# A change to a kernel

A Trainium2 kernel in Tile for eight cores. Each change is traced through the code before it is run; then its result is given, and at the end why.

## The inputs

From the reference program:

~~~python
kernel_name = 'mk_prb_d1_jaxref_r8_f80d06'
~~~

The reference program's inputs, by name, type and shape, before any split over the cores:

~~~text
L0_attn_x: bfloat16 [2, 1024, 128]
L0_attn_Wsq: bfloat16 [128, 128]
L0_attn_bsq: bfloat16 [128]
L0_attn_Wsk: bfloat16 [128, 128]
L0_attn_bsk: bfloat16 [128]
L0_attn_Wsv: bfloat16 [128, 128]
L0_attn_bsv: bfloat16 [128]
L0_attn_Wg: bfloat16 [16, 128]
L0_attn_bg: bfloat16 [16]
L0_attn_Wq: bfloat16 [128, 128]
L0_attn_bq: bfloat16 [128]
L0_attn_Wk: bfloat16 [128, 128]
L0_attn_bk: bfloat16 [128]
L0_attn_Wv: bfloat16 [128, 128]
L0_attn_bv: bfloat16 [128]
L0_attn_Wo: bfloat16 [128, 128]
L0_attn_bo: bfloat16 [128]
L0_attn_temp: bfloat16 [1, 16, 1, 1]
L0_ffn_ln1_w: bfloat16 [4, 128]
L0_ffn_ln2_w: bfloat16 [4, 128]
L0_ffn_wq: bfloat16 [4, 128, 1024]
L0_ffn_wk: bfloat16 [4, 128, 256]
L0_ffn_wv: bfloat16 [4, 128, 256]
L0_ffn_wo: bfloat16 [4, 1024, 128]
L0_ffn_wr: bfloat16 [4, 128, 8]
L0_ffn_wg: bfloat16 [4, 8, 128, 256]
L0_ffn_wu: bfloat16 [4, 8, 128, 256]
L0_ffn_wd: bfloat16 [4, 8, 256, 128]
~~~

## The kernel

This version passes the check below.

~~~python
import numpy as np
import concourse.bass as bass
from concourse import mybir
AF = mybir.ActivationFunctionType
ALU = mybir.AluOpType
BF = mybir.dt.bfloat16
F32 = mybir.dt.float32
F16 = mybir.dt.float16
U32 = mybir.dt.uint32
PSUM = bass.MemoryType.PSUM
GROUP = [list(range(8))]
L = 4
IMG = [[7], [6], [5, 1], [4, 0], [3, 2]]
def input_shard_spec():
    c8 = ("core_a", "core_b", "hbm")
    return {
        "L0_attn_Wsq": (c8, None), "L0_attn_Wsk": (c8, None), "L0_attn_Wsv": (c8, None),
        "L0_attn_bsq": (c8,), "L0_attn_bsk": (c8,), "L0_attn_bsv": (c8,),
        "L0_attn_Wg": (c8, None), "L0_attn_bg": (c8,),
    }
INV = [1065353216, 1061157137, 1058010522, 1054337179, 1050798235, 1047712803, 1043732615, 1040747895,
       1036831949, 1033475085, 1030116802, 1026341397, 1023510243, 1019364175, 1016180025, 1012562930,
       1008981770, 1005959600, 1001931932, 998911607, 995049016, 991652109, 988353832, 984533390,
       981668463, 977573004, 974350870, 970790693, 967166816, 964208661, 960132947, 957076594]
def _tables():
    i = np.arange(128)
    p = np.arange(128)
    d = p % 64
    inv = np.array(INV, np.uint32).view(np.float32)[d % 32]
    sign = np.where(d < 32, -1.0, 1.0)
    rope = np.zeros((8, 128, 2, 128), np.float32)
    mask = np.zeros((8, 128, 128), np.float32)
    for r in range(8):
        pos = (8 * (127 - i) + r).astype(np.float32)
        ang = (pos[None, :] * inv[:, None]).astype(np.float32).astype(np.float64)
        rope[r, :, 0] = np.cos(ang)
        rope[r, :, 1] = np.sin(ang) * sign[:, None]
        for half in range(2):
            for odd in range(2):
                for q in range(32):
                    for key in range(128):
                        rk, ii = key // 16, key % 16 + 16 * odd
                        ok = q < ii or (q == ii and rk <= r)
                        mask[r, half * 64 + odd * 32 + q, key] = 0.0 if ok else -8e9
    idq = np.zeros((128, 2, 4, 32), np.float32)
    for half in range(2):
        for odd in range(2):
            for q in range(32):
                idq[half * 64 + odd * 32 + q, odd, :, q] = 1.0
    selk = np.zeros((16, 128), np.float32)
    selv = np.zeros((16, 128), np.float32)
    selg = np.zeros((2, 128), np.float32)
    selh = np.zeros((128, 16), np.float32)
    for hh in range(2):
        for dd in range(8):
            for e in range(8):
                s = hh * 64 + dd * 8 + e
                selk[hh * 8 + dd, s] = 1
                selv[hh * 8 + e, s] = 1
                selg[hh, s] = 1
                selh[s, hh * 8 + e] = 1
    hmask = np.zeros((128, 4), np.float32)
    for ch in range(128):
        hmask[ch, ch // 8 % 4] = 1
    return rope, mask, idq, selk, selv, selg, selh, hmask
def kernel(tc, ins, outs):
    nc = tc.nc
    out = outs[0]
    A = lambda n: ins["L0_attn_" + n]
    Fw = lambda n: ins["L0_ffn_" + n]
    rope_np, mask_np, idq_np, selk_np, selv_np, selg_np, selh_np, hmask_np = _tables()
    V, S, G, T, SY = nc.vector, nc.scalar, nc.gpsimd, nc.tensor, nc.sync
    with tc.tile_pool(name="cst", bufs=1) as cp, tc.tile_pool(name="wk", bufs=2) as wp, \
            tc.tile_pool(name="ps", bufs=2, space=PSUM) as ps, \
            nc.allow_non_contiguous_dma(reason="strided loads"):
        def const(name, arr, dt=BF):
            t = cp.tile(list(arr.shape), dt, name=name)
            d = nc.inline_tensor(arr.astype(np.float32), name="c_" + name)
            S.dma_start(out=t[:], in_=d[:])
            return t
        def psS():
            return ps.tile([128, 512], F32, name="psS", tag="S", bufs=3)
        def psO():
            return ps.tile([128, 512], F32, name="psO", tag="O", bufs=2)
        def psM():
            return ps.tile([128, 512], F32, name="psM", tag="M", bufs=3)
        pid = SY.partition_id()
        xo = cp.tile([128, 2, 128], BF, name="xo")
        SY.dma_start(out=xo[:], in_=A("x").rearrange("b (i r) c -> r i b c", r=8)[bass.ds(pid, 1)].rearrange("o i b c -> (o i) b c"))
        ident = const("ident", np.eye(128), F32)
        jrev = const("jrev", np.eye(128)[::-1].copy(), F32)
        identb = cp.tile([128, 128], BF, name="identb")
        V.tensor_copy(out=identb[:], in_=ident[:])
        rope_d = nc.inline_tensor(rope_np, name="c_rope")
        mask_d = nc.inline_tensor(mask_np, name="c_mask")
        rope = cp.tile([128, 2, 128], F32, name="rope")
        SY.dma_start(out=rope[:], in_=rope_d[bass.ds(pid, 1)].rearrange("o p t i -> (o p) t i"))
        maskf = cp.tile([128, 128], F32, name="maskf")
        SY.dma_start(out=maskf[:], in_=mask_d[bass.ds(pid, 1)].rearrange("o p k -> (o p) k"))
        maskT = cp.tile([128, 128], BF, name="maskT")
        G.tensor_copy(out=maskT[:], in_=maskf[:])
        ln1 = cp.tile([128, L], BF, name="ln1b")
        ln2 = cp.tile([128, L], BF, name="ln2b")
        SY.dma_start(out=ln1[:], in_=Fw("ln1_w").rearrange("l c -> c l"))
        SY.dma_start(out=ln2[:], in_=Fw("ln2_w").rearrange("l c -> c l"))
        lnf = cp.tile([128, 2, L], F32, name="lnf")
        V.tensor_copy(out=lnf[:, 0], in_=ln1[:])
        V.tensor_copy(out=lnf[:, 1], in_=ln2[:])
        wq, wqr, wk, wkr, wv, wo, wr, wg, wu, wd = ([None] * L for _ in range(10))
        def load_qkv(l):
            wq[l] = cp.tile([128, 2, 4, 2, 2, 32], BF, name=f"wq{l}", tag=f"wq{l % 2}")
            src = Fw("wq")[l].rearrange("c (gp hf m s z) -> c gp hf m s z", gp=2, hf=2, m=4, s=2)
            for gp in range(2):
                for hf in range(2):
                    SY.dma_start(out=wq[l][:, gp, :, hf], in_=src[:, gp, hf])
            wk[l] = cp.tile([128, 2, 2, 2, 32], BF, name=f"wk{l}", tag=f"wk{l % 2}")
            SY.dma_start(out=wk[l][:], in_=Fw("wk")[l].rearrange("c (gp hf s z) -> c gp hf s z", gp=2, hf=2, s=2))
            wv[l] = cp.tile([128, 256], BF, name=f"wv{l}", tag=f"wv{l % 2}")
            SY.dma_start(out=wv[l][:], in_=Fw("wv")[l])
            wqr[l] = cp.tile([128, 2, 4, 2, 2, 32], BF, name=f"wqr{l}", tag=f"wqr{l % 2}")
            wkr[l] = cp.tile([128, 2, 2, 2, 32], BF, name=f"wkr{l}", tag=f"wkr{l % 2}")
            if l == 0:
                for t, r_ in ((wk[l], wkr[l]), (wq[l], wqr[l])):
                    tv = t[:].rearrange("c g h s z -> c (g h) s z") if t is wk[l] else t[:].rearrange("c g m h s z -> c (g m h) s z")
                    rv = r_[:].rearrange("c g h s z -> c (g h) s z") if t is wk[l] else r_[:].rearrange("c g m h s z -> c (g m h) s z")
                    for s in range(2):
                        V.tensor_copy(out=rv[:, :, s], in_=tv[:, :, 1 - s])
            else:
                for s in range(2):
                    SY.dma_start(out=wkr[l][:].rearrange("c g h s z -> c (g h) s z")[:, :, s], in_=wk[l][:].rearrange("c g h s z -> c (g h) s z")[:, :, 1 - s])
                    SY.dma_start(out=wqr[l][:].rearrange("c g m h s z -> c (g m h) s z")[:, :, s], in_=wq[l][:].rearrange("c g m h s z -> c (g m h) s z")[:, :, 1 - s])
        def load_rest(l):
            wo[l] = cp.tile([128, 2, 4, 128], BF, name=f"wo{l}", tag="wo")
            wsrc = Fw("wo")[l].rearrange("(gp hf m d) c -> hf d gp m c", gp=2, hf=2, m=4)
            for hf in range(2):
                for gp in range(2):
                    SY.dma_start(out=wo[l][hf * 64:hf * 64 + 64, gp], in_=wsrc[hf][:, gp])
            wr[l] = wrf[:, l]
            wg[l] = cp.tile([128, 8, 256], BF, name=f"wg{l}", tag="wg")
            wu[l] = cp.tile([128, 8, 256], BF, name=f"wu{l}", tag="wu")
            wd[l] = cp.tile([128, 8, 2, 128], BF, name=f"wd{l}", tag="wd")
            for (t, n) in ((wg, "wg"), (wu, "wu")):
                SY.dma_start(out=t[l][:], in_=Fw(n)[l].rearrange("e c f -> c e f"))
            SY.dma_start(out=wd[l][:], in_=Fw("wd")[l].rearrange("e (f p) c -> p e f c", p=128))
        load_qkv(0)
        wrb = cp.tile([128, L, 8], BF, name="wrb")
        SY.dma_start(out=wrb[:], in_=Fw("wr").rearrange("l c e -> c l e"))
        wrf = cp.tile([128, L, 8], F32, name="wrf")
        G.tensor_copy(out=wrf[:], in_=wrb[:])
        idf = wp.tile([128, 2, 4, 32], F32, name="idf", tag="qs")
        idd = nc.inline_tensor(idq_np, name="c_idq")
        S.dma_start(out=idf[:], in_=idd[:])
        idq = cp.tile([128, 2, 4, 32], BF, name="idq")
        G.tensor_copy(out=idq[:], in_=idf[:])
        nhalf = cp.tile([128, 64], F32, name="nhalf")
        V.memset(nhalf[:], -0.5)
        iota8 = const("iota8", np.tile(np.arange(8), (128, 1)), F32)
        def powrs(dst, src, n):
            G.tensor_tensor(out=dst, in0=src, in1=nhalf[:, :n], op=ALU.pow)
        xn = cp.tile([128, 2, 128], F32, name="xn")
        mv = cp.tile([128, 2, 2], F32, name="mv")
        rs = cp.tile([128, 2], F32, name="rs")
        st = cp.tile([128, 2, 6], F32, name="st")
        for b in range(2):
            V.bn_stats(out=st[:, b], in_=xo[:, b])
            V.bn_aggr(out=mv[:, b], in_=st[:, b])
        ve = cp.tile([128, 2], F32, name="ve")
        V.tensor_scalar(out=ve[:], in0=mv[:, :, 1], scalar1=1e-5, scalar2=None, op0=ALU.add)
        powrs(rs[:], ve[:], 2)
        for b in range(2):
            V.tensor_scalar(out=xn[:, b], in0=xo[:, b], scalar1=mv[:, b, 0:1], scalar2=rs[:, b:b + 1], op0=ALU.subtract, op1=ALU.mult)
        xnT_all = cp.tile([128, 8, 2, 128], BF, name="xnT_all", tag="gall")
        def bcast(dst, src, stream=None, **kw):
            with tc.collective(replica_groups=GROUP, shared_outs=[dst], sems=1, stream=stream) as cc:
                (recv,) = cc.sems
                cc.remote_dma_broadcast_einops(dst, src, remote_sem=recv, **kw)
                cc.wait_inc(recv, 16, acquire=[dst])
        va_own = [cp.tile([128, 2, 4, 65], F16, name=f"va_own{k}") for k in range(2)]
        for k in range(2):
            G.memset(va_own[k][:, 0, :, 64:65], 1.0)
            G.memset(va_own[k][:, 1, :, 64:65], 0.0)
        def hilo(dst_hi, dst_lo, src, scale=None, eng=None):
            if scale is None:
                S.copy(out=dst_hi, in_=src)
                if dst_lo is not None:
                    (eng or V).tensor_tensor(out=dst_lo, in0=src, in1=dst_hi, op=ALU.subtract)
            else:
                S.activation(dst_hi, src, AF.Copy, scale=scale)
                if dst_lo is not None:
                    V.scalar_tensor_tensor(out=dst_lo, in0=src, scalar=scale, in1=dst_hi, op0=ALU.mult, op1=ALU.subtract)
        def rms(x, nm, idt=None):
            ss = wp.tile([128, 1], F32, name="ss" + nm, tag="ss")
            jk = wp.tile([128, 128], F32, name="jk" + nm, tag="jk")
            V.scalar_tensor_tensor(out=jk[:], in0=x, scalar=1.0, in1=x, op0=ALU.mult, op1=ALU.mult, accum_out=ss[:])
            ms = wp.tile([128, 1], F32, name="ms" + nm, tag="ms")
            V.tensor_scalar(out=ms[:], in0=ss[:], scalar1=1.0 / 128, scalar2=1e-5, op0=ALU.mult, op1=ALU.add)
            rr = wp.tile([128, 1], F32, name="rr" + nm, tag="rr")
            powrs(rr[:], ms[:], 1)
            h = wp.tile([128, 128], F32, name="h" + nm, tag="h")
            V.tensor_scalar(out=h[:], in0=x, scalar1=rr[:], scalar2=None, op0=ALU.mult)
            pm = psM()
            yield
            yield
            yield
            if idt is None:
                T.transpose(pm[:, :128], h[:], ident[:])
            else:
                T.matmul(pm[:, :128], h[:], idt[:], start=True, stop=True)
            return pm
        xf = cp.tile([128, 2, 128], F32, name="xf0")
        KTs, VAs, QTs, oTs = {}, {}, {}, {}
        x = [xf[:, 0], xf[:, 1]]
        def project(l, b):
            nh = 2 if l < L - 1 else 1
            pm = yield from (rms(x[b], "1") if l else rms(xn[:, b], "1", jrev))
            yield
            hT = wp.tile([128, 2, 128], F16, name="hT", tag="hT")
            hilo(hT[:, 0], hT[:, 1], pm[:, :128], lnf[:, 0, l:l + 1])
            yield
            KG = cp.tile([128, 8, nh, 2, 128], F16, name=f"KG{l}{b}", tag=f"KG{b}")
            KT = cp.tile([128, 2, 2, 8, 8, 16], F16, name=f"KT{l}{b}", tag=f"KT{b}")
            VA = cp.tile([128, 8, nh, 4, 65], F16, name=f"VA{l}{b}", tag=f"VA{b}")
            QT = cp.tile([128, 2, 2, 4, 4, 32], F16, name=f"QT{l}{b}", tag=f"QT{b}")
            KTs[b], VAs[b], QTs[b] = KT, VA, QT
            kown = wp.tile([128, 2, 2, 128], F16, name="kown", tag="kown")
            kp = psM()
            for gp in range(2):
                for w, z in ((wk, 0), (wkr, 1)):
                    for hl in range(2):
                        T.matmul(kp[:, (gp * 2 + z) * 128:(gp * 2 + z + 1) * 128], w[l][:, gp].rearrange("c h s z -> c (h s z)"), hT[:, hl], start=(hl == 0), stop=(hl == 1))
            tab = rope[:].rearrange("p z i -> p (z i)").unsqueeze(1)
            ktmp = wp.tile([128, 2, 2, 128], F32, name="ktmp", tag="ktmp", bufs=1)
            V.tensor_tensor(out=ktmp[:].rearrange("p g z i -> p g (z i)"), in0=kp[:].rearrange("p (g zi) -> p g zi", g=2), in1=tab.to_broadcast([128, 2, 256]), op=ALU.mult)
            ks = wp.tile([128, 2, 128], F32, name="ks", tag="ks", bufs=1)
            V.tensor_tensor(out=ks[:], in0=ktmp[:, :, 0], in1=ktmp[:, :, 1], op=ALU.add)
            V.tensor_copy(out=kown[:, 0], in_=ks[:])
            if nh == 2:
                V.tensor_tensor(out=kown[:, 1], in0=ks[:], in1=kown[:, 0], op=ALU.subtract)
            bcast(KG[:].rearrange("p r h g i -> p r (h g i)"), kown[:, :nh].rearrange("p h g i -> p (h g i)"), stream=f"k{b}", repeat="R p f -> S p R f")
            vp = psM()
            for hl in range(2):
                T.matmul(vp[:, :256], hT[:, hl], wv[l][:], start=(hl == 0), stop=(hl == 1))
            vo = va_own[b]
            hilo(vo[:, 0, :, 0:64], vo[:, 1, :, 0:64] if nh == 2 else None, vp[:, :256].rearrange("p (g d) -> p g d", g=4))
            bcast(VA[:].rearrange("p j h g d -> p j (h g d)"), vo[:, :nh].rearrange("p h g d -> p (h g d)"), stream=f"v{b}", repeat="R (j ii) f -> S (R ii) j f", sizes={"j": 8, "ii": 16})
            yield
            for gp in range(2):
                for mp in range(2):
                    qp = psM()
                    for m2 in range(2):
                        m = mp * 2 + m2
                        for w, z in ((wq, 0), (wqr, 1)):
                            for hl in range(2):
                                T.matmul(qp[:, (m2 * 2 + z) * 128:(m2 * 2 + z + 1) * 128], w[l][:, gp, m].rearrange("c h s z -> c (h s z)"), hT[:, hl], start=(hl == 0), stop=(hl == 1))
                    qt = wp.tile([128, 2, 2, 128], F32, name="qtmp", tag="qtmp", bufs=2)
                    V.tensor_tensor(out=qt[:].rearrange("p m z i -> p m (z i)"), in0=qp[:].rearrange("p (c zi) -> p c zi", c=2), in1=tab.to_broadcast([128, 2, 256]), op=ALU.mult)
                    qs = wp.tile([128, 2, 4, 32], F32, name="qs", tag="qs", bufs=2)
                    G.tensor_tensor(out=qs[:].rearrange("p m c q -> p m (c q)"), in0=qt[:, :, 0], in1=qt[:, :, 1], op=ALU.add)
                    qr = qs[:].rearrange("p m c q -> p c m q")
                    ms = slice(mp * 2, mp * 2 + 2)
                    S.copy(out=QT[:, 0, gp, :, ms], in_=qr)
                    if nh == 2:
                        V.tensor_tensor(out=QT[:, 1, gp, :, ms], in0=qr, in1=QT[:, 0, gp, :, ms], op=ALU.subtract)
                    yield
            for gp in range(2):
                for hl in range(nh):
                    (V if gp == 0 else G).tensor_copy(out=KT[:, hl, gp], in_=KG[:, :, hl, gp].rearrange("p r (j ii) -> p j r ii", ii=16))
        turn = [0]
        def attend(l, b):
            hp = l < L - 1
            KT, VA, QT = KTs[b], VAs[b], QTs[b]
            oT = wp.tile([128, 2, 2, 4, 4, 32], F16, name="oT", tag="oT", bufs=2)
            oTs[b] = oT
            work = [(gp, im) for gp in range(2) for im in range(5)]
            tiles = {}
            acc = {}
            def scores(gp, im):
                sp = [psS(), psS()]
                off = 0
                for jj in IMG[im]:
                    n = 128 * (jj // 2 + 1)
                    ql = lambda hl, hs: QT[hs, hl, gp, 0:jj // 2 + 1].rearrange("p c m q -> p (c m q)")
                    kl = lambda hl, hs: KT[hs, hl, gp, jj].rearrange("p r ii -> p (r ii)")
                    for pi, (a, c) in enumerate(((0, 0), (1, 0), (0, 1)) if hp else ((0, 0),)):
                        for hf in range(2):
                            hs = slice(hf * 64, hf * 64 + 64)
                            T.matmul(sp[hf][:, off:off + n], kl(a, hs), ql(c, hs), start=(pi == 0), stop=False, skip_group_check=True)
                    for hf in range(2):
                        hs = slice(hf * 64, hf * 64 + 64)
                        T.matmul(sp[hf][:, off + n - 128:off + n], maskT[hs, :], idq[hs, jj % 2].rearrange("p m q -> p (m q)"), start=False, stop=True, skip_group_check=True)
                    off += n
                for hf in range(2):
                    if hp:
                        pt = wp.tile([128, 512], F32, name="pt", tag="pt", bufs=10)
                        S.activation(pt[:], sp[hf][:], AF.Exp, scale=0.125)
                        phi = pt[:].bitcast(BF).rearrange("p (n two) -> p n two", two=2)[:, :, 1]
                        plo = wp.tile([128, 512], BF, name="plo", tag="plo", bufs=10)
                        turn[0] += 1
                        eng = G if turn[0] % 3 == 0 else V
                        eng.tensor_tensor(out=plo[:], in0=pt[:], in1=phi, op=ALU.subtract)
                        tiles[gp, im, hf] = (phi, plo)
                    else:
                        pb = wp.tile([128, 512], BF, name="pb", tag="plo", bufs=10)
                        S.activation(pb[:], sp[hf][:], AF.Exp, scale=0.125)
                        tiles[gp, im, hf] = (pb, None)
            def av(gp, im):
                for hf in range(2):
                    hi, lo = tiles[gp, im, hf]
                    g = 2 * gp + hf
                    first = im == 0
                    if first:
                        acc[hf] = psO()
                    ov = acc[hf][:, :260].rearrange("p (c d) -> p c d", c=4)
                    off = 0
                    for jj in IMG[im]:
                        for c in range(jj // 2 + 1):
                            cs = slice(off + c * 128, off + c * 128 + 128)
                            mms = [(hi[:, cs], 0)]
                            if lo is not None:
                                mms += [(hi[:, cs], 1), (lo[:, cs], 0)]
                            for k, (w, vh) in enumerate(mms):
                                T.matmul(ov[:, c], w, VA[:, jj, vh, g], start=first, stop=(im == 4 and k == len(mms) - 1), skip_group_check=True)
                                first = False
                        off += 128 * (jj // 2 + 1)
                if im == 4:
                    on = wp.tile([128, 4, 2, 64], F32, name="on", tag="on", bufs=2)
                    ons[gp] = on
                    with tc.high_priority():
                        for hf in range(2):
                            ov = acc[hf][:, :260].rearrange("p (c d) -> p c d", c=4)
                            rec = wp.tile([128, 4, 1], F32, name="rec", tag="rec", bufs=4)
                            V.reciprocal(out=rec[:], in_=ov[:, :, 64:65])
                            V.tensor_tensor(out=on[:, :, hf], in0=ov[:, :, 0:64], in1=rec[:].to_broadcast([128, 4, 64]), op=ALU.mult)
            def otr(gp):
                on = ons[gp]
                pm = psS()
                for c in range(4):
                    T.transpose(pm[:, c * 128:(c + 1) * 128], on[:, c].rearrange("p h d -> p (h d)"), ident[:])
                pv = pm[:].rearrange("p (c m q) -> p m c q", c=4, m=4)
                hilo(oT[:, 0, gp], oT[:, 1, gp], pv)
            ons = {}
            lag = 3
            for k in range(len(work) + lag):
                if k < len(work):
                    scores(*work[k])
                    yield
                if k >= lag:
                    if k - lag == 6:
                        otr(0)
                    av(*work[k - lag])
                    yield
            yield
            otr(1)
        def moe(l, b):
            hp = l < L - 1
            oT = oTs[b]
            x1 = wp.tile([128, 128], F32, name="x1", tag="x1", bufs=3)
            pm = psM()
            n = 0
            for hl in range(2):
                for gp in range(2):
                    for m in range(4):
                        T.matmul(pm[:, :128], oT[:, hl, gp, m].rearrange("p c q -> p (c q)"), wo[l][:, gp, m], start=(n == 0), stop=(n == 15))
                        n += 1
            V.tensor_tensor(out=x1[:], in0=pm[:, :128], in1=x[b], op=ALU.add)
            V.tensor_scalar(out=x1[:], in0=x1[:], scalar1=100.0, scalar2=-100.0, op0=ALU.min, op1=ALU.max)
            pm = yield from rms(x1[:], "2")
            h2T = wp.tile([128, 2, 128], F16, name="h2T", tag="h2T")
            hilo(h2T[:, 0], h2T[:, 1] if hp else None, pm[:, :128], lnf[:, 1, l:l + 1])
            h2f = wp.tile([128, 128], F32, name="h2f", tag="h2f")
            V.tensor_scalar(out=h2f[:], in0=pm[:, :128], scalar1=lnf[:, 1, l:l + 1], scalar2=None, op0=ALU.mult)
            yield
            hls = range(2 if hp else 1)
            parts = {}
            def up(e):
                gu = psM()
                for z, w in enumerate((wg, wu)):
                    for f in range(2):
                        for hl in hls:
                            o0 = z * 256 + f * 128
                            T.matmul(gu[:, o0:o0 + 128], w[l][:, e, f * 128:(f + 1) * 128], h2T[:, hl], start=(hl == 0), stop=(hl == hls[-1]))
                tg = wp.tile([128, 256], F32, name="tg", tag="tg", bufs=3)
                S.activation(tg[:], gu[:, 0:256], AF.Tanh, scale=0.5)
                ag = wp.tile([128, 256], F32, name="ag", tag="ag", bufs=3)
                V.scalar_tensor_tensor(out=ag[:], in0=tg[:], scalar=1.0, in1=gu[:, 0:256], op0=ALU.add, op1=ALU.mult)
                if hp:
                    hh = wp.tile([128, 2, 128], F32, name="hh", tag="hh", bufs=5)
                    V.tensor_tensor(out=hh[:].rearrange("p f t -> p (f t)"), in0=ag[:], in1=gu[:, 256:512], op=ALU.mult)
                    hi = hh[:].bitcast(BF).rearrange("p f (n two) -> p f n two", two=2)[:, :, :, 1]
                    hlo = wp.tile([128, 2, 128], BF, name="hlo", tag="hlo", bufs=6)
                    G.tensor_tensor(out=hlo[:], in0=hh[:], in1=hi, op=ALU.subtract)
                    parts[e] = (hi, hlo)
                else:
                    hb = wp.tile([128, 2, 128], BF, name="hb", tag="hlo", bufs=6)
                    V.tensor_tensor(out=hb[:].rearrange("p f t -> p (f t)"), in0=ag[:], in1=gu[:, 256:512], op=ALU.mult)
                    parts[e] = (hb,)
            up(0)
            lg = wp.tile([128, 8], F32, name="lg", tag="lg")
            pm = psM()
            T.matmul(pm[:, :8], h2f[:], wr[l], start=True, stop=True)
            V.tensor_copy(out=lg[:], in_=pm[:, :8])
            mx = wp.tile([128, 8], F32, name="mx", tag="mx")
            ix = wp.tile([128, 8], U32, name="ix", tag="ix")
            V.max(out=mx[:], in_=lg[:])
            V.max_index(out=ix[:], in_max=mx[:], in_values=lg[:])
            ixf = wp.tile([128, 2], F32, name="ixf", tag="ixf")
            V.tensor_copy(out=ixf[:], in_=ix[:, 0:2])
            dl = wp.tile([128, 1], F32, name="dl", tag="dl")
            V.tensor_tensor(out=dl[:], in0=mx[:, 0:1], in1=mx[:, 1:2], op=ALU.subtract)
            th = wp.tile([128, 1], F32, name="th", tag="th")
            S.activation(th[:], dl[:], AF.Tanh, scale=0.5)
            w12 = wp.tile([128, 2], F32, name="w12", tag="w12")
            V.tensor_scalar(out=w12[:, 0:1], in0=th[:], scalar1=0.25, scalar2=0.25, op0=ALU.mult, op1=ALU.add)
            V.tensor_scalar(out=w12[:, 1:2], in0=th[:], scalar1=-0.25, scalar2=0.25, op0=ALU.mult, op1=ALU.add)
            cb = wp.tile([128, 2, 8], F32, name="cb", tag="cb")
            for k in range(2):
                V.tensor_scalar(out=cb[:, k], in0=iota8[:], scalar1=ixf[:, k:k + 1], scalar2=w12[:, k:k + 1], op0=ALU.is_equal, op1=ALU.mult)
            comb = wp.tile([128, 8], F32, name="comb", tag="comb")
            V.tensor_tensor(out=comb[:], in0=cb[:, 0], in1=cb[:, 1], op=ALU.add)
            prev = x1
            def down(es):
                nonlocal prev
                dp = psM()
                for k, e in enumerate(es):
                    n = 0
                    for part in parts[e]:
                        for f in range(2):
                            T.matmul(dp[:, k * 128:(k + 1) * 128], part[:, f], wd[l][:, e, f], start=(n == 0), stop=(n == 2 * len(parts[e]) - 1))
                            n += 1
                for k, e in enumerate(es):
                    nx = wp.tile([128, 128], F32, name="acc", tag="acc", bufs=4)
                    V.scalar_tensor_tensor(out=nx[:], in0=dp[:, k * 128:(k + 1) * 128], scalar=comb[:, e:e + 1], in1=prev[:], op0=ALU.mult, op1=ALU.add)
                    prev = nx
            for e in range(1, 8):
                up(e)
                yield
                if e in (4, 6):
                    down((e - 4, e - 3))
                    yield
            down((4, 5))
            yield
            yield
            down((6, 7))
            x2 = wp.tile([128, 128], F32, name="x2", tag="x2", bufs=4)
            V.tensor_scalar(out=x2[:], in0=prev[:], scalar1=100.0, scalar2=-100.0, op0=ALU.min, op1=ALU.max)
            x[b] = x2[:]
            yield
        def chain(l, b):
            yield from moe(l, b)
            if l + 1 < L:
                yield from project(l + 1, b)
                if b == 1:
                    load_rest(l + 1)
        def run(*items):
            live = [[g, rate, 0.0] for g, rate in items if g is not None]
            while live:
                for it in list(live):
                    it[2] += it[1]
                    while it[2] >= 1 and it in live:
                        it[2] -= 1
                        if next(it[0], "end") == "end":
                            live.remove(it)
        def take(g, n):
            for _ in range(n):
                if next(g, "end") == "end":
                    return
                yield
        def branch():
            bo_bc = cp.tile([128, 128], BF, name="bo_bc")
            bq_bc = cp.tile([128, 128], BF, name="bq_bc")
            bk_bc = cp.tile([128, 128], BF, name="bk_bc")
            bv_bc = cp.tile([128, 128], BF, name="bv_bc")
            for t, n in ((bo_bc, "bo"), (bq_bc, "bq"), (bk_bc, "bk"), (bv_bc, "bv")):
                SY.dma_start(out=t[:], in_=A(n).rearrange("(o c) -> o c", o=1).to_broadcast([128, 128]))
            tmpb = cp.tile([128, 16], BF, name="tmpb")
            SY.dma_start(out=tmpb[:], in_=A("temp").rearrange("a h c d -> a (h c d)").to_broadcast([128, 16]))
            WT = {}
            for n in ("Wq", "Wk", "Wv", "Wo"):
                wraw = cp.tile([128, 128], BF, name="raw" + n)
                SY.dma_start(out=wraw[:], in_=A(n)[:, :])
                pw = psM()
                T.transpose(pw[:].bitcast(BF)[:, :128], wraw[:], identb[:])
                WT[n] = cp.tile([128, 128], BF, name="T" + n)
                S.copy(out=WT[n][:], in_=pw[:].bitcast(BF)[:, :128])
            tp = cp.tile([128, 16], F32, name="tp")
            V.tensor_copy(out=tp[:], in_=tmpb[:])
            tneg = cp.tile([128, 16], F32, name="tneg")
            V.tensor_scalar(out=tneg[:], in0=tp[:], scalar1=-1.0, scalar2=None, op0=ALU.mult)
            tabs = cp.tile([128, 16], F32, name="tabs")
            V.tensor_tensor(out=tabs[:], in0=tp[:], in1=tneg[:], op=ALU.max)
            tex = cp.tile([128, 16], F32, name="tex")
            S.activation(tex[:], tabs[:], AF.Exp, scale=-1.0)
            tln = cp.tile([128, 16], F32, name="tln")
            selk = const("selkf", selk_np, F32)
            selv = const("selvf", selv_np, F32)
            selg = const("selgf", selg_np, F32)
            selh = const("selhf", selh_np, F32)
            hmask = const("hmask", hmask_np, F32)
            sb = {}
            for t, n in ((selk, "k"), (selv, "v"), (selg, "g"), (selh, "h")):
                sb[n] = cp.tile(list(t.shape), BF, name="selb" + n)
                G.tensor_copy(out=sb[n][:], in_=t[:])
            repW, repB = {}, {}
            for n, bn, sel, rows in (("Wsk", "bsk", "k", 16), ("Wsv", "bsv", "v", 16), ("Wsq", "bsq", "k", 16), ("Wg", "bg", "g", 2)):
                wraw = cp.tile([rows, 129], BF, name="raw" + n)
                SY.dma_start(out=wraw[:, :128], in_=A(n)[:, :])
                SY.dma_start(out=wraw[:, 128:129], in_=A(bn).rearrange("(r o) -> r o", o=1))
                pw = psM()
                T.matmul(pw[:, :128], wraw[:, :128], sb[sel][:], start=True, stop=True)
                T.matmul(pw[:, 128:129], sb[sel][:], wraw[:, 128:129], start=True, stop=True)
                repW[n] = cp.tile([128, 128], BF, name="rep" + n)
                repB[n] = cp.tile([128, 1], F32, name="rb" + n)
                V.tensor_copy(out=repW[n][:], in_=pw[:, :128])
                V.tensor_copy(out=repB[n][:], in_=pw[:, 128:129])
            hbg = cp.tile([128, 1], F32, name="hbg")
            V.tensor_scalar(out=hbg[:], in0=repB["Wg"][:], scalar1=0.5, scalar2=None, op0=ALU.mult)
            yield
            hs_src = cp.tile([16, 8, 2, 128], BF, name="hs_src")
            for b in range(2):
                rhs = [xnT_all[:, :, b, c * 64:(c + 1) * 64].rearrange("p r i -> p i r") for c in range(2)]
                prevm = None
                for c in range(2):
                    def proj(n):
                        p = psM()
                        T.matmul(p[:].rearrange("p (i r) -> p i r", r=8), repW[n][:], rhs[c], start=True, stop=True)
                        return p[:]
                    g = wp.tile([128, 512], F32, name="gate", tag="pt", bufs=10)
                    S.activation(g[:], proj("Wg"), AF.Tanh, scale=0.5, bias=hbg[:])
                    G.tensor_scalar(out=g[:], in0=g[:], scalar1=-0.5, scalar2=0.5, op0=ALU.mult, op1=ALU.add)
                    vv = wp.tile([128, 512], F32, name="vv", tag="pt", bufs=10)
                    S.activation(vv[:], proj("Wsv"), AF.Identity, bias=repB["Wsv"][:])
                    kv = wp.tile([128, 512], F32, name="kv", tag="pt", bufs=10)
                    V.scalar_tensor_tensor(out=kv[:], in0=proj("Wsk"), scalar=repB["Wsk"][:], in1=vv[:], op0=ALU.add, op1=ALU.mult)
                    mm = wp.tile([128, 512], F32, name="mm", tag="pt", bufs=10)
                    V.tensor_tensor_scan(out=mm[:], data0=g[:], data1=kv[:], initial=0.0 if prevm is None else prevm, op0=ALU.mult, op1=ALU.add)
                    prevm = mm[:, 511:512]
                    qm = wp.tile([128, 512], BF, name="qm", tag="plo", bufs=10)
                    V.scalar_tensor_tensor(out=qm[:], in0=proj("Wsq"), scalar=repB["Wsq"][:], in1=mm[:], op0=ALU.add, op1=ALU.mult)
                    yield
                    ph = psM()
                    T.matmul(ph[:16, :], sb["h"][:], qm[:], start=True, stop=True)
                    V.tensor_copy(out=hs_src[:, :, b, c * 64:(c + 1) * 64].rearrange("p r i -> p i r"), in_=ph[:16, :].rearrange("p (i r) -> p i r", r=8))
                    yield
            hsT = cp.tile([128, 2, 128], BF, name="hsT")
            bcast(hsT[:].rearrange("p b i -> p (b i)"), hs_src[:].rearrange("p s b i -> p (s b i)"), stream="x", rearrange="R k (S n) -> S (R k) n")
            yield
            qk = cp.tile([128, 2, 2, 128], F32, name="qk")
            bva = cp.tile([128, 2, 16, 9], BF, name="bva")
            G.memset(bva[:, :, :, 8:9], 1.0)
            bVA = cp.tile([128, 8, 2, 16, 9], BF, name="bVA")
            for z, (n, bb) in enumerate((("Wq", bq_bc), ("Wk", bk_bc))):
                for b in range(2):
                    pw = psS()
                    T.matmul(pw[:, :128], hsT[:, b], WT[n][:], start=True, stop=True)
                    V.tensor_tensor(out=qk[:, z, b], in0=pw[:, :128], in1=bb[:], op=ALU.add)
            for b in range(2):
                pw = psS()
                T.matmul(pw[:, :128], xnT[:, b], WT["Wv"][:], start=True, stop=True)
                V.tensor_tensor(out=bva[:, b, :, 0:8], in0=pw[:, :128].rearrange("p (h d) -> p h d", h=16), in1=bv_bc[:].rearrange("p (h d) -> p h d", h=16), op=ALU.add)
            bcast(bVA[:].rearrange("p r b h d -> p r (b h d)"), bva[:].rearrange("p b h d -> p (b h d)"), stream="x", repeat="R p f -> S p R f")
            yield
            sq = cp.tile([128, 64, 8], F32, name="sq")
            qk64 = qk[:].rearrange("p z b (h d) -> p (z b h) d", h=16)
            V.tensor_tensor(out=sq[:], in0=qk64, in1=qk64, op=ALU.mult)
            n2 = cp.tile([128, 64], F32, name="n2")
            V.reduce_sum(out=n2[:], in_=sq[:], axis=mybir.AxisListType.X)
            V.tensor_scalar(out=n2[:], in0=n2[:], scalar1=1e-24, scalar2=None, op0=ALU.max)
            rn = cp.tile([128, 64, 1], F32, name="rn")
            S.activation(n2[:], n2[:], AF.Ln)
            S.activation(tln[:], tex[:], AF.Ln, bias=1.0)
            S.activation(rn[:].rearrange("p a o -> p (a o)"), n2[:], AF.Exp, scale=-0.5)
            spt = cp.tile([128, 16], F32, name="spt")
            V.scalar_tensor_tensor(out=spt[:], in0=tp[:], scalar=0.0, in1=tln[:], op0=ALU.max, op1=ALU.add)
            for b in range(2):
                V.tensor_tensor(out=rn[:, b * 16:(b + 1) * 16, 0], in0=rn[:, b * 16:(b + 1) * 16, 0], in1=spt[:], op=ALU.mult)
            qkn = cp.tile([128, 2, 2, 128], BF, name="qkn")
            V.tensor_tensor(out=qkn[:].rearrange("p z b (h d) -> p (z b h) d", h=16), in0=qk64, in1=rn[:].to_broadcast([128, 64, 8]), op=ALU.mult)
            bk_own = cp.tile([128, 2, 128], BF, name="bk_own")
            bq_own = cp.tile([128, 2, 128], BF, name="bq_own")
            for z, t in ((1, bk_own), (0, bq_own)):
                pw = psS()
                for b in range(2):
                    T.transpose(pw[:].bitcast(BF)[:, b * 128:(b + 1) * 128], qkn[:, z, b], identb[:])
                V.tensor_copy(out=t[:].rearrange("p b i -> p (b i)"), in_=pw[:].bitcast(BF)[:, :256])
            bKT = cp.tile([128, 8, 2, 128], BF, name="bKT")
            bcast(bKT[:].rearrange("p r b i -> p r (b i)"), bk_own[:].rearrange("p b i -> p (b i)"), stream="x", repeat="R p f -> S p R f")
            Qm = cp.tile([128, 2, 4, 128], BF, name="Qm")
            for k in range(4):
                G.tensor_scalar(out=Qm[:, :, k], in0=bq_own[:], scalar1=hmask[:, k:k + 1], scalar2=1.0, op0=ALU.mult, op1=ALU.mult)
            yield
            bon = cp.tile([128, 2, 16, 8], BF, name="bon")
            for b in range(2):
                fo = None
                for r in range(8):
                    bps = []
                    for c in range(4):
                        sp = psS()
                        rows = slice(c * 32, c * 32 + 32)
                        T.matmul(sp[:], bKT[rows, r, b], Qm[rows, b].rearrange("p h q -> p (h q)"), start=True, stop=True, tile_position=(c * 32, 0))
                        bp = wp.tile([128, 4, 128], BF, name="bp", tag="plo", bufs=10)
                        S.activation(bp[:].rearrange("p h q -> p (h q)"), sp[:], AF.Exp)
                        bps.append(bp)
                        if c == 1:
                            yield
                    yield
                    fp = psS()
                    for h in range(16):
                        T.matmul(fp[:, h * 9:(h + 1) * 9], bps[h // 4][:, h % 4], bVA[:, r, b, h], start=(h == 0), stop=True, skip_group_check=True)
                    nf = wp.tile([128, 16, 9], F32, name="fo", tag="fo", bufs=2)
                    fpv = fp[:, :144].rearrange("p (h d) -> p h d", h=16)
                    if fo is None:
                        V.tensor_copy(out=nf[:], in_=fpv)
                    else:
                        V.tensor_tensor(out=nf[:], in0=fpv, in1=fo[:], op=ALU.add)
                    fo = nf
                    yield
                brec = wp.tile([128, 16, 1], F32, name="brec")
                V.reciprocal(out=brec[:], in_=fo[:, :, 8:9])
                V.tensor_tensor(out=bon[:, b], in0=fo[:, :, 0:8], in1=brec[:].to_broadcast([128, 16, 8]), op=ALU.mult)
            boT = cp.tile([128, 2, 128], BF, name="boT")
            pw = psS()
            for b in range(2):
                T.transpose(pw[:].bitcast(BF)[:, b * 128:(b + 1) * 128], bon[:, b].rearrange("p h d -> p (h d)"), identb[:])
            V.tensor_copy(out=boT[:].rearrange("p b i -> p (b i)"), in_=pw[:].bitcast(BF)[:, :256])
            pw = psS()
            for b in range(2):
                T.matmul(pw[:, b * 128:(b + 1) * 128], boT[:, b], WT["Wo"][:], start=True, stop=True)
            res = cp.tile([128, 2, 128], F32, name="res")
            resh.append(res)
            V.tensor_tensor(out=res[:], in0=pw[:, :256].rearrange("p (b c) -> p b c", b=2), in1=bo_bc[:].unsqueeze(1).to_broadcast([128, 2, 128]), op=ALU.add)
            V.tensor_tensor(out=res[:], in0=res[:], in1=xo[:], op=ALU.add)
        resh = []
        bg = branch()
        load_rest(0)
        run((project(0, 0), 1))
        pm = psM()
        T.matmul(pm[:, :256], jrev[:], xn[:].rearrange("p b c -> p (b c)"), start=True, stop=True)
        V.tensor_copy(out=xf[:].rearrange("p b c -> p (b c)"), in_=pm[:, :256])
        pm = psM()
        for b in range(2):
            T.transpose(pm[:, b * 128:(b + 1) * 128], xn[:, b], ident[:])
        xnT = cp.tile([128, 2, 128], BF, name="xnT")
        S.copy(out=xnT[:].rearrange("p b c -> p (b c)"), in_=pm[:, :256])
        run((project(0, 1), 1))
        bcast(xnT_all[:].rearrange("p r b i -> p r (b i)"), xnT[:].rearrange("p b i -> p (b i)"), stream="x", repeat="R p f -> S p R f")
        with tc.manual_schedule(engines={mybir.EngineType.PE}):
            run((attend(0, 0), 1), (take(bg, 11), 0.5))
            for l in range(L):
                if l + 1 < L:
                    load_qkv(l + 1)
                n, rb = (10, 0.4) if l == 0 else ((5, 0.2) if l < L - 1 else (60, 0.9))
                run((chain(l, 0), 1.7), (attend(l, 1), 1), (take(bg, n), rb))
                run((chain(l, 1), 1.7), (attend(l + 1, 0) if l + 1 < L else None, 1), (take(bg, n if l < L - 2 else 12), rb if l < L - 2 else 0.6))
            run((bg, 1))
        xfin = cp.tile([128, 256], F32, name="xfin")
        for b in range(2):
            pf = psM()
            T.matmul(pf[:, :128], jrev[:], x[b], start=True, stop=True)
            V.tensor_copy(out=xfin[:, b * 128:(b + 1) * 128], in_=pf[:, :128])
        res = resh[0]
        fin = cp.tile([128, 2, 128], BF, name="fin")
        V.tensor_tensor(out=fin[:].rearrange("p b c -> p (b c)"), in0=xfin[:], in1=res[:].rearrange("p b c -> p (b c)"), op=ALU.add)
        fin_all = cp.tile([128, 8, 2, 128], BF, name="fin_all", tag="gall")
        bcast(fin_all[:].rearrange("p r b c -> p r (b c)"), fin[:].rearrange("p b c -> p (b c)"), repeat="R p f -> S p R f")
        for b in range(2):
            SY.dma_start(out=out[b].rearrange("(i r) c -> i r c", r=8), in_=fin_all[:, :, b])
~~~

## The check

Each version is built for the chip and then run in the instruction-level simulator with its race detector on. The run must end, and the outputs must be finite and agree with the reference within bounds. A version can fail by a data race, a semaphore race, a deadlock, NaN or inf, wrong values, a read of memory that it has not written, or a refusal by the build. The simulator fills memory that was never written with NaN and refuses most reads of bytes that still belong to an earlier tile. Tile gives a tile its slot at its first write; tiles of one tag take their slots in the order in which the code first writes them, while other ready work may be reordered; a deadlock over slots is found when the kernel is built.

## Change 1, to the kernel above

~~~diff
--- before.py
+++ after.py
@@ -108,17 +108,17 @@
         V.tensor_copy(out=lnf[:, 1], in_=ln2[:])
         wq, wqr, wk, wkr, wv, wo, wr, wg, wu, wd = ([None] * L for _ in range(10))
         def load_qkv(l):
-            wq[l] = cp.tile([128, 2, 4, 2, 2, 32], BF, name=f"wq{l}", tag=f"wq{l % 2}")
+            wq[l] = cp.tile([128, 2, 4, 2, 2, 32], BF, name=f"wq{l}", tag="wq")
             src = Fw("wq")[l].rearrange("c (gp hf m s z) -> c gp hf m s z", gp=2, hf=2, m=4, s=2)
             for gp in range(2):
                 for hf in range(2):
                     SY.dma_start(out=wq[l][:, gp, :, hf], in_=src[:, gp, hf])
-            wk[l] = cp.tile([128, 2, 2, 2, 32], BF, name=f"wk{l}", tag=f"wk{l % 2}")
+            wk[l] = cp.tile([128, 2, 2, 2, 32], BF, name=f"wk{l}", tag="wk")
             SY.dma_start(out=wk[l][:], in_=Fw("wk")[l].rearrange("c (gp hf s z) -> c gp hf s z", gp=2, hf=2, s=2))
-            wv[l] = cp.tile([128, 256], BF, name=f"wv{l}", tag=f"wv{l % 2}")
+            wv[l] = cp.tile([128, 256], BF, name=f"wv{l}", tag="wv")
             SY.dma_start(out=wv[l][:], in_=Fw("wv")[l])
-            wqr[l] = cp.tile([128, 2, 4, 2, 2, 32], BF, name=f"wqr{l}", tag=f"wqr{l % 2}")
-            wkr[l] = cp.tile([128, 2, 2, 2, 32], BF, name=f"wkr{l}", tag=f"wkr{l % 2}")
+            wqr[l] = cp.tile([128, 2, 4, 2, 2, 32], BF, name=f"wqr{l}", tag="wqr")
+            wkr[l] = cp.tile([128, 2, 2, 2, 32], BF, name=f"wkr{l}", tag="wkr")
             if l == 0:
                 for t, r_ in ((wk[l], wkr[l]), (wq[l], wqr[l])):
                     tv = t[:].rearrange("c g h s z -> c (g h) s z") if t is wk[l] else t[:].rearrange("c g m h s z -> c (g m h) s z")
@@ -217,9 +217,9 @@
             hT = wp.tile([128, 2, 128], F16, name="hT", tag="hT")
             hilo(hT[:, 0], hT[:, 1], pm[:, :128], lnf[:, 0, l:l + 1])
             yield
-            KG = cp.tile([128, 8, nh, 2, 128], F16, name=f"KG{l}{b}", tag=f"KG{b}")
+            KG = cp.tile([128, 8, nh, 2, 128], F16, name=f"KG{l}{b}", tag="KG")
             KT = cp.tile([128, 2, 2, 8, 8, 16], F16, name=f"KT{l}{b}", tag=f"KT{b}")
-            VA = cp.tile([128, 8, nh, 4, 65], F16, name=f"VA{l}{b}", tag=f"VA{b}")
+            VA = cp.tile([128, 8, nh, 4, 65], F16, name=f"VA{l}{b}", tag=f"VA{b}{l % 2}")
             QT = cp.tile([128, 2, 2, 4, 4, 32], F16, name=f"QT{l}{b}", tag=f"QT{b}")
             KTs[b], VAs[b], QTs[b] = KT, VA, QT
             kown = wp.tile([128, 2, 2, 128], F16, name="kown", tag="kown")
@@ -237,15 +237,16 @@
             if nh == 2:
                 V.tensor_tensor(out=kown[:, 1], in0=ks[:], in1=kown[:, 0], op=ALU.subtract)
             bcast(KG[:].rearrange("p r h g i -> p r (h g i)"), kown[:, :nh].rearrange("p h g i -> p (h g i)"), stream=f"k{b}", repeat="R p f -> S p R f")
-            vp = psM()
-            for hl in range(2):
-                T.matmul(vp[:, :256], hT[:, hl], wv[l][:], start=(hl == 0), stop=(hl == 1))
-            vo = va_own[b]
-            hilo(vo[:, 0, :, 0:64], vo[:, 1, :, 0:64] if nh == 2 else None, vp[:, :256].rearrange("p (g d) -> p g d", g=4))
-            bcast(VA[:].rearrange("p j h g d -> p j (h g d)"), vo[:, :nh].rearrange("p h g d -> p (h g d)"), stream=f"v{b}", repeat="R (j ii) f -> S (R ii) j f", sizes={"j": 8, "ii": 16})
             yield
             for gp in range(2):
                 for mp in range(2):
+                    if gp == 0 and mp == 1:
+                        vp = psM()
+                        for hl in range(2):
+                            T.matmul(vp[:, :256], hT[:, hl], wv[l][:], start=(hl == 0), stop=(hl == 1))
+                        vo = va_own[b]
+                        hilo(vo[:, 0, :, 0:64], vo[:, 1, :, 0:64] if nh == 2 else None, vp[:, :256].rearrange("p (g d) -> p g d", g=4))
+                        bcast(VA[:].rearrange("p j h g d -> p j (h g d)"), vo[:, :nh].rearrange("p h g d -> p (h g d)"), stream=f"v{b}", repeat="R (j ii) f -> S (R ii) j f", sizes={"j": 8, "ii": 16})
                     qp = psM()
                     for m2 in range(2):
                         m = mp * 2 + m2
@@ -350,6 +351,7 @@
                     av(*work[k - lag])
                     yield
             yield
+            yield
             otr(1)
         def moe(l, b):
             hp = l < L - 1
@@ -369,6 +371,7 @@
             hilo(h2T[:, 0], h2T[:, 1] if hp else None, pm[:, :128], lnf[:, 1, l:l + 1])
             h2f = wp.tile([128, 128], F32, name="h2f", tag="h2f")
             V.tensor_scalar(out=h2f[:], in0=pm[:, :128], scalar1=lnf[:, 1, l:l + 1], scalar2=None, op0=ALU.mult)
+            yield
             yield
             hls = range(2 if hp else 1)
             parts = {}
@@ -516,35 +519,44 @@
             V.tensor_scalar(out=hbg[:], in0=repB["Wg"][:], scalar1=0.5, scalar2=None, op0=ALU.mult)
             yield
             hs_src = cp.tile([16, 8, 2, 128], BF, name="hs_src")
-            for b in range(2):
-                rhs = [xnT_all[:, :, b, c * 64:(c + 1) * 64].rearrange("p r i -> p i r") for c in range(2)]
-                prevm = None
-                for c in range(2):
+            prevm = [None, None]
+            pend = []
+            def flush():
+                b, c, qm = pend.pop(0)
+                ph = psM()
+                T.matmul(ph[:16, :], sb["h"][:], qm[:], start=True, stop=True)
+                S.copy(out=hs_src[:, :, b, c * 64:(c + 1) * 64].rearrange("p r i -> p i r"), in_=ph[:16, :].rearrange("p (i r) -> p i r", r=8))
+            for c in range(2):
+                for b in range(2):
+                    rhs = xnT_all[:, :, b, c * 64:(c + 1) * 64].rearrange("p r i -> p i r")
                     def proj(n):
                         p = psM()
-                        T.matmul(p[:].rearrange("p (i r) -> p i r", r=8), repW[n][:], rhs[c], start=True, stop=True)
+                        T.matmul(p[:].rearrange("p (i r) -> p i r", r=8), repW[n][:], rhs, start=True, stop=True)
                         return p[:]
                     g = wp.tile([128, 512], F32, name="gate", tag="pt", bufs=10)
                     S.activation(g[:], proj("Wg"), AF.Tanh, scale=0.5, bias=hbg[:])
                     G.tensor_scalar(out=g[:], in0=g[:], scalar1=-0.5, scalar2=0.5, op0=ALU.mult, op1=ALU.add)
                     vv = wp.tile([128, 512], F32, name="vv", tag="pt", bufs=10)
                     S.activation(vv[:], proj("Wsv"), AF.Identity, bias=repB["Wsv"][:])
+                    yield
                     kv = wp.tile([128, 512], F32, name="kv", tag="pt", bufs=10)
                     V.scalar_tensor_tensor(out=kv[:], in0=proj("Wsk"), scalar=repB["Wsk"][:], in1=vv[:], op0=ALU.add, op1=ALU.mult)
-                    mm = wp.tile([128, 512], F32, name="mm", tag="pt", bufs=10)
-                    V.tensor_tensor_scan(out=mm[:], data0=g[:], data1=kv[:], initial=0.0 if prevm is None else prevm, op0=ALU.mult, op1=ALU.add)
-                    prevm = mm[:, 511:512]
+                    pq = proj("Wsq")
+                    mm = wp.tile([128, 512], F32, name="mm", tag="qtmp", bufs=2)
+                    V.tensor_tensor_scan(out=mm[:], data0=g[:], data1=kv[:], initial=0.0 if prevm[b] is None else prevm[b], op0=ALU.mult, op1=ALU.add)
+                    prevm[b] = mm[:, 511:512]
                     qm = wp.tile([128, 512], BF, name="qm", tag="plo", bufs=10)
-                    V.scalar_tensor_tensor(out=qm[:], in0=proj("Wsq"), scalar=repB["Wsq"][:], in1=mm[:], op0=ALU.add, op1=ALU.mult)
-                    yield
-                    ph = psM()
-                    T.matmul(ph[:16, :], sb["h"][:], qm[:], start=True, stop=True)
-                    V.tensor_copy(out=hs_src[:, :, b, c * 64:(c + 1) * 64].rearrange("p r i -> p i r"), in_=ph[:16, :].rearrange("p (i r) -> p i r", r=8))
-                    yield
+                    V.scalar_tensor_tensor(out=qm[:], in0=pq, scalar=repB["Wsq"][:], in1=mm[:], op0=ALU.add, op1=ALU.mult)
+                    pend.append((b, c, qm))
+                    yield
+                    if len(pend) > 1:
+                        flush()
+            yield
+            flush()
             hsT = cp.tile([128, 2, 128], BF, name="hsT")
             bcast(hsT[:].rearrange("p b i -> p (b i)"), hs_src[:].rearrange("p s b i -> p (s b i)"), stream="x", rearrange="R k (S n) -> S (R k) n")
             yield
-            qk = cp.tile([128, 2, 2, 128], F32, name="qk")
+            qk = wp.tile([128, 2, 2, 128], F32, name="qk", tag="pt", bufs=10)
             bva = cp.tile([128, 2, 16, 9], BF, name="bva")
             G.memset(bva[:, :, :, 8:9], 1.0)
             bVA = cp.tile([128, 8, 2, 16, 9], BF, name="bVA")
@@ -559,7 +571,7 @@
                 V.tensor_tensor(out=bva[:, b, :, 0:8], in0=pw[:, :128].rearrange("p (h d) -> p h d", h=16), in1=bv_bc[:].rearrange("p (h d) -> p h d", h=16), op=ALU.add)
             bcast(bVA[:].rearrange("p r b h d -> p r (b h d)"), bva[:].rearrange("p b h d -> p (b h d)"), stream="x", repeat="R p f -> S p R f")
             yield
-            sq = cp.tile([128, 64, 8], F32, name="sq")
+            sq = wp.tile([128, 64, 8], F32, name="sq", tag="pt", bufs=10)
             qk64 = qk[:].rearrange("p z b (h d) -> p (z b h) d", h=16)
             V.tensor_tensor(out=sq[:], in0=qk64, in1=qk64, op=ALU.mult)
             n2 = cp.tile([128, 64], F32, name="n2")
@@ -573,7 +585,7 @@
             V.scalar_tensor_tensor(out=spt[:], in0=tp[:], scalar=0.0, in1=tln[:], op0=ALU.max, op1=ALU.add)
             for b in range(2):
                 V.tensor_tensor(out=rn[:, b * 16:(b + 1) * 16, 0], in0=rn[:, b * 16:(b + 1) * 16, 0], in1=spt[:], op=ALU.mult)
-            qkn = cp.tile([128, 2, 2, 128], BF, name="qkn")
+            qkn = wp.tile([128, 2, 2, 128], BF, name="qkn", tag="plo", bufs=10)
             V.tensor_tensor(out=qkn[:].rearrange("p z b (h d) -> p (z b h) d", h=16), in0=qk64, in1=rn[:].to_broadcast([128, 64, 8]), op=ALU.mult)
             bk_own = cp.tile([128, 2, 128], BF, name="bk_own")
             bq_own = cp.tile([128, 2, 128], BF, name="bq_own")
~~~

### Trace

1. The diff, hunk by hunk.
 - `load_qkv`: tags `wq0/wq1`, `wk0/1`, `wv0/1`, `wqr0/1`, `wkr0/1` become one tag each, in pool `cp` (bufs=1).
 - `project`: `KG` of both batches shares the tag `"KG"`; `VA` gets tags `VA{b}{l % 2}`.
 - `project`: the `vp` matmuls, `hilo` into `va_own[b]` and the `v{b}` broadcast move into the q loop at gp=0, mp=1.
 - `attend` and `moe`: one extra `yield` each.
 - `branch`: the scan loop goes from b outside to c outside, `prevm` becomes a list, `flush` delays `ph`, `mm` moves from tag `"pt"` (10 slots) to `"qtmp"` (2 slots), and the `hs_src` copy moves from V to S.
 - `qk` and `sq` move from `cp` to tag `"pt"`, `qkn` to tag `"plo"`.

2. Weight tags: is `wq[l+1]` loaded over `wq[l]` before its last reader has been written into the program? `load_qkv(1)` comes after `run((project(0, 0), 1))` and `run((project(0, 1), 1))`. `load_qkv(2)` comes at l=1, after both `chain(0, b)` runs, which hold `project(1, b)`. `run` empties its list before returning, so every reader of the old tile precedes the new load. Tile then makes the load wait for the release. For l≥1 `wkr[l]` is a DMA from `wk[l]`, a tracked dependency. Closed.

3. `KG` with one slot: the readers are the `tensor_copy` instructions into `KT` at the end of `project`. `project(0,0)` is complete before `project(0,1)`, and `chain(l,0)` before `chain(l,1)`, so at most one KG is in use in code order. The remote write declares `shared_outs=[dst]`, so the slot is an operand of the collective and its reuse is tied to the release. The streams `k0` and `k1` keep separate names. The nh=1 tile of layer 3 fits the 8192-byte slot. No cycle is visible here.

4. `VA`: who reads it, and is it written by then? `attend(l+1, b)` starts in a run after the one holding `project(l+1, b)`, so the moved broadcast still precedes it. `vo` is `va_own[b]`, whose ones column is set by the early memset, and slot parity removes reuse between neighbouring layers. `hT` and `wv[l]` are both live at the moved matmul. With gp=0, mp=1 the block is met exactly once. Closed.

5. Space per partition: VA grows by 2×8320 = 16640 bytes. KG gives back 8192. The weights give back 2048+512+512+2048+512 = 5632. `qk`, `sq` and `qkn` give back 2048+2048+1024 = 5120. The net is a fall of 2304 bytes, so space closes.

6. `flush`: are the four pieces each copied once? Appends make lengths 1, 2, 2, 2; a flush follows the second, third and fourth, and one comes after the loop. That is four flushes, in order (0,0), (1,0), (0,1), (1,1) as (b,c). `S.copy` reads PSUM `ph[:16, :]` and writes SBUF, which the Trainium skill (PSUM page) allows to ScalarE. All of `hs_src` is written before its broadcast.

7. PSUM tag M: `pq = proj("Wsq")` is taken before the scan and holds one of three slots until `qm` reads it. `Wsk` is released by `kv`. The consumers are V instructions whose inputs `g` and `vv` come from earlier matmuls, so nothing about M alone blocks.

8. Now `mm`. The lines are `mm = wp.tile([128, 512], F32, name="mm", tag="qtmp", bufs=2)`, the scan with `initial=0.0 if prevm[b] is None else prevm[b]`, and `prevm[b] = mm[:, 511:512]`. `prevm[b]` is a view of the tile, not a copy. Is each old `mm` free when the next needs a slot?
 - Trip 1 (c=0, b=0): mm1 takes a qtmp slot. Its readers are `qm` of trip 1 and, through `prevm[0]`, the scan of trip 3.
 - Trip 2 (c=0, b=1): mm2 takes the other slot. Its readers are `qm` of trip 2 and, through `prevm[1]`, the scan of trip 4.
 - Trip 3 (c=1, b=0): the scan writes mm3, its first write, so a slot of qtmp must be free before this scan can issue. The same scan reads mm1.
 - Trip 4 (c=1, b=1): the scan writes mm4 and reads mm2.

9. Which slot could mm3 get? A tile's release depends on all its accessors. mm1 is released only after the scan of trip 3, the instruction that is asking for the slot. mm2 is released only after the scan of trip 4, and mm4 is first written after mm3 in the tag's order. Both slots are therefore held by tiles whose release lies at or behind the scan of trip 3. The 2 slots are fixed by `bufs=2`, also on `qt`.

10. Could the neighbouring `qt` tiles open a way? `qt` in `project` shares the tag. One first written between mm2 and mm3 would itself wait for one of the same two releases; one written before mm1 frees normally but adds no third slot. They can only bring the block forward. Before the change, `mm` was in a tag of 10 slots, and only its own predecessor was held across a scan.

11. Remaining places. `qk` and `sq` in `"pt"`: `attend` keeps up to 4×2 = 8 tiles of 10, and these two make 10. `g` and `vv` held over the new yield make 10 as well; `kv` as eleventh can wait for `av` matmuls that do not need it. `qkn` is 1024 bytes, the size of a `plo` slot. The extra yields only shift interleaving.

12. Weighing: the new sharing of weights and KG closes by program order. The scan of trip 3 needs a slot that only its own completion, or that of a later scan, can free. This depends on no timing, and is met when slots are assigned at build. The forecast is a deadlock over the qtmp slots.

Verdict before the run: it deadlocks (chance of passing: 3 in 100).

### Result

The version deadlocked.

~~~text
concourse.bass_interp.DeadlockException: Deadlock detected!
Tile wo1_2960 (needed by I-2961, InstDMACopy from kernel.py::137) is waiting for a slot of tag 'wo' of pool 'cst' (bufs=1); all of that tag's slots are held by wo0_174.
Tile wg1_2965 (needed by I-2968, InstDMACopy from kernel.py::143) is waiting for a slot of tag 'wg' of pool 'cst' (bufs=1); all of that tag's slots are held by wg0_179.
Tile wu1_2966 (needed by I-2969, InstDMACopy from kernel.py::143) is waiting for a slot of tag 'wu' of pool 'cst' (bufs=1); all of that tag's slots are held by wu0_180.
Tile wd1_2967 (needed by I-2970, InstDMACopy from kernel.py::144) is waiting for a slot of tag 'wd' of pool 'cst' (bufs=1); all of that tag's slots are held by wd0_181.
Tile wq2_3142 (needed by I-3143, InstDMACopy from kernel.py::115) is waiting for a slot of tag 'wq' of pool 'cst' (bufs=1); all of that tag's slots are held by wq1_1124.
Tile wk2_3147 (needed by I-3148, InstDMACopy from kernel.py::117) is waiting for a slot of tag 'wk' of pool 'cst' (bufs=1); all of that tag's slots are held by wk1_1129.
Tile wv2_3149 (needed by I-3150, InstDMACopy from kernel.py::119) is waiting for a slot of tag 'wv' of pool 'cst' (bufs=1); all of that tag's slots are held by wv1_1131.
Tile KG11_2777 (needed by I-2797, InstRemoteDMABroadcastHostgenTriggerAnt from kernel.py::174) is waiting for a slot of tag 'KG' of pool 'cst' (bufs=1); all of that tag's slots are held by KG10_1804.
Tile mm_918 (needed by I-919, InstTensorScalarPtr from kernel.py::546) is waiting for a slot of tag 'qtmp' of pool 'wk' (bufs=2); all of that tag's slots are held by mm_686, mm_789.
If the tiles on a line above must be live at the same time, raise bufs= for their tag or give some of them another tag.
Core 0, ins I-921, InstTensorScalarPtr from kernel.py::549 deadlocked waiting for instruction I-919, InstTensorScalarPtr from kernel.py::546 to complete in instruction I-921
[cut]
~~~

## Trying a fix

Step 9 of the trace found this fault. The `qtmp` line names it: mm_918 is the third trip's tile, written by scan I-919, and mm_686 and mm_789 are those of trips 1 and 2. Copying the last column to `carry` ends each hold early.

~~~diff
--- before.py
+++ after.py
@@ -521,4 +521,5 @@
             hs_src = cp.tile([16, 8, 2, 128], BF, name="hs_src")
             prevm = [None, None]
+            carry = cp.tile([128, 2], F32, name="carry")
             pend = []
             def flush():
@@ -545,5 +546,6 @@
                     mm = wp.tile([128, 512], F32, name="mm", tag="qtmp", bufs=2)
                     V.tensor_tensor_scan(out=mm[:], data0=g[:], data1=kv[:], initial=0.0 if prevm[b] is None else prevm[b], op0=ALU.mult, op1=ALU.add)
-                    prevm[b] = mm[:, 511:512]
+                    V.tensor_copy(out=carry[:, b:b + 1], in_=mm[:, 511:512])
+                    prevm[b] = carry[:, b:b + 1]
                     qm = wp.tile([128, 512], BF, name="qm", tag="plo", bufs=10)
                     V.scalar_tensor_tensor(out=qm[:], in0=pq, scalar=repB["Wsq"][:], in1=mm[:], op0=ALU.add, op1=ALU.mult)
~~~

Each `mm` is now released after its own trip's copy and `qm`, so two slots serve four trips. `carry` adds 8 bytes per partition before padding, against a fall of 2304. All four trips fall beside `attend(0, 0)`, where `kv` as eleventh `pt` tile waits only for an `av` that nothing blocks. The remaining risk is a fault hidden so far, in the single `KG` slot shared by two streams or in the shared weights. Chance of passing: 82 in 100.

The patched version passed the check.

The pass confirms that the early release of each `mm` removes the cycle, and that no hidden fault in `KG` or the shared weights fails this check. It does not show which hunk is safe alone, and the patched version was not run on a chip. The patch cures the fault for the check and keeps the whole change. It gives up 8 bytes before padding and four small copies; the two at c=1 are never read.

## Why change 1 failed

A slot is taken at the new tile's first write and freed after the old tile's last accessor. The rule is Tile's, and it covers a view: `mm[:, 511:512]` keeps all 512 columns in use. The writing instruction cannot supply its own slot when it also reads the old tile. Before the change one chain was open at a time, in a tag of 10 slots.

On a chip. The build stops while the instructions are being ordered, so no program exists and nothing reaches a chip.

The trace in hindsight. The forecast was right, and by the real cause. Steps 8 and 9 decided it, and they hold.

Recounted: the space sum of step 5 holds (8192 + 5632 + 5120 − 16640 = 2304 bytes fewer), as do the four flushes of step 6 and the 8 tiles of 10 in step 11.

Step 11's "`kv` as eleventh can wait for `av` matmuls that do not need it" was left untraced through the PE order. The patched version passed with `lag = 3` and `"pt"` at 10 slots, both unchanged, so that wait closes no cycle there. The `KG` wait in the message does not contradict step 3, since the patched version keeps the single slot and passes.

To carry over. When a loop-carried value is a view of a pool tile, look at each instruction that first writes a tile of that tag. Count the earlier tiles of the tag whose last accessor is that instruction itself, or one that cannot run before it. The count must stay below the tag's `bufs`.
